# A change to a kernel

A Trainium2 kernel in Tile for eight cores. Each change is traced through the code before it is run; then its result is given, and at the end why.

## The inputs

From the reference program:

~~~python
kernel_name = 'mk_seq_postln_d1_jaxref_r4_318cc2'
_drawn_inputs = setup_float32
def setup_float32(seed: int=0):
    np.random.seed(seed)
    _w = jnp.asarray
    def _L0_attn_setup():
        import jax, jax.numpy as jnp
        import numpy as np
        key = jax.random.key(0)
        ks = jax.random.split(key, 5)
        B, S, D = (1, 1024, 512)
        H, Dh = (16, 128)
        scale = 1.0 / np.sqrt(D).astype(np.float32)
        return {'x': jax.random.normal(ks[0], (B, S, D), dtype=jnp.float32), 'W_K': jax.random.normal(ks[1], (H, Dh, D), dtype=jnp.float32) * scale, 'W_Q': jax.random.normal(ks[2], (H, Dh, D), dtype=jnp.float32) * scale, 'W_V': jax.random.normal(ks[3], (H, Dh, D), dtype=jnp.float32) * scale, 'W_O': jax.random.normal(ks[4], (D, H * Dh), dtype=jnp.float32) * scale}
    _L0_attn_in = _L0_attn_setup()
    def _L0_ffn_setup():
        import jax, jax.numpy as jnp
        import numpy as np
        B, T = (1, 128)
        DIM = 512
        MOE_INTER = 352
        N_EXPERTS = 64
        TOPK = 6
        N_SHARED = 2
        SHARED_INTER = N_SHARED * MOE_INTER
        CAPACITY = 128
        ROUTE_SCALE = 1.0
        key = jax.random.key(0)
        ks = jax.random.split(key, 8)
        def w(k, shape, fan_in):
            return jax.random.normal(k, shape, jnp.float32) * fan_in ** (-0.5)
        return {'x': jax.random.normal(ks[0], (B, T, DIM), jnp.float32), 'gate_w': w(ks[1], (N_EXPERTS, DIM), DIM), 'w1': w(ks[2], (N_EXPERTS, MOE_INTER, DIM), DIM), 'w2': w(ks[3], (N_EXPERTS, DIM, MOE_INTER), MOE_INTER), 'w3': w(ks[4], (N_EXPERTS, MOE_INTER, DIM), DIM), 'sw1': w(ks[5], (SHARED_INTER, DIM), DIM), 'sw2': w(ks[6], (DIM, SHARED_INTER), SHARED_INTER), 'sw3': w(ks[7], (SHARED_INTER, DIM), DIM)}
    _L0_ffn_in = _L0_ffn_setup()
    _d = {'L0_attn_x': _L0_attn_in['x'], 'L0_attn_W_K': _L0_attn_in['W_K'], 'L0_attn_W_Q': _L0_attn_in['W_Q'], 'L0_attn_W_V': _L0_attn_in['W_V'], 'L0_attn_W_O': _L0_attn_in['W_O'], 'L0_ffn_gate_w': _L0_ffn_in['gate_w'], 'L0_ffn_w1': _L0_ffn_in['w1'], 'L0_ffn_w2': _L0_ffn_in['w2'], 'L0_ffn_w3': _L0_ffn_in['w3'], 'L0_ffn_sw1': _L0_ffn_in['sw1'], 'L0_ffn_sw2': _L0_ffn_in['sw2'], 'L0_ffn_sw3': _L0_ffn_in['sw3']}
    _x0 = _d['L0_attn_x']
    _d['L0_attn_x'] = jax.random.normal(jax.random.fold_in(jax.random.key(0), 1), (1, 2048, 512), dtype=_x0.dtype)
    del _x0
    return _d
def setup_float32(seed=0):
    import zlib
    import numpy as np
    out = dict(_drawn_inputs(seed))
    spreads = {}
    factors = {}
    for name, (base, spread) in spreads.items():
        noise = np.random.default_rng([zlib.crc32(name.encode()), seed]).standard_normal(out[name].shape)
        drawn = base * np.exp(spread * noise) if base else spread * noise
        out[name] = jnp.asarray(drawn.astype(out[name].dtype))
    for name, factor in factors.items():
        out[name] = (out[name] * factor).astype(out[name].dtype)
    return out
def setup_inputs():
    return {k: jnp.asarray(v).astype(jnp.bfloat16) for k, v in setup_float32(0).items()}
~~~

## The kernel

This version passes the check below. Parts that the changes do not touch are left out, as marked.

~~~python
import concourse.bass as bass
import concourse.tile as tile
from concourse import mybir
from concourse.kernels.custom_comms.operand import get_peer_info
from concourse.libnrt import ArmIdentity, PhysicalAddress, logical_to_physical_core_id
AX = ("core_a", "core_b", "hbm")
BF = mybir.dt.bfloat16
F32 = mybir.dt.float32
I32 = mybir.dt.int32
U32 = mybir.dt.uint32
ACT = mybir.ActivationFunctionType
OP = mybir.AluOpType
AXX = mybir.AxisListType.X
ET = mybir.EngineType
SAFE_LO, SAFE_HI = 1e-20, 1e30
RG = [list(range(8))]
# ... lines 17 to 29 left out
def root_routes():
    routes, incs = {}, {}
    for k in range(128):
# ... lines 33 to 37 left out
        if rank:
            incs[root] = incs.get(root, 0) + bin(peer.peer_dma_mask).count("1")
    return routes, incs
def kernel(tc, ins, outs):
# ... lines 42 to 45 left out
    WK, WQ, WV, WO = (ins["L0_attn_W_" + s] for s in "KQVO")
    GW, W1, W2, W3, SW1, SW2, SW3 = (
# ... lines 48 to 52 left out
    with ExitStack() as st:
        cst = st.enter_context(tc.tile_pool(name="cst", bufs=1))
        ps_b = st.enter_context(tc.tile_pool(name="ps_b", bufs=5, space=bass.MemoryType.PSUM))
        ps_z = st.enter_context(tc.tile_pool(name="ps_z", bufs=3, space=bass.MemoryType.PSUM))
        dr = st.enter_context(tc.tile_pool(name="dr", bufs=1, space=bass.MemoryType.DRAM))
        wk = st.enter_context(tc.tile_pool(name="wk", bufs=1))
        wn = st.enter_context(tc.tile_pool(name="wn", bufs=3))
        pp = st.enter_context(tc.tile_pool(name="pp", bufs=5))
        ident = cst.tile([128, 128], BF, name="ident")
# ... lines 62 to 67 stand in the diff
            if evac_n[0] % 2:
# ... lines 69 to 91 stand in the diff
        Xd = dr.tile([2048, 512], BF, name="Xd")
        Pd = dr.tile([2176, 512], BF, name="Pd")
        triu = cst.tile([128, 128], BF, name="triu")
        nc.gpsimd.memset(triu[:], 1.0)
        nc.gpsimd.affine_select(out=triu[:], in_=triu[:], compare_op=OP.is_ge, fill=0.0, base=0,
                                pattern=[[1, 128]], channel_multiplier=-1)
        mhalf = cst.tile([128, 1], F32, name="mhalf")
        nc.gpsimd.memset(mhalf[:], -0.5)
        onef = cst.tile([128, 1], F32, name="onef")
        nc.gpsimd.memset(onef[:], 1.0)
        ones = cst.tile([128, 128], BF, name="ones")
        nc.gpsimd.memset(ones[:], 1.0)
        io16 = cst.tile([128, 16], F32, name="io16")
        nc.gpsimd.iota(io16[:], pattern=[[1, 16]], base=0, channel_multiplier=0, allow_small_or_imprecise_dtypes=True)
        tok2 = cst.tile([128, 2], F32, name="tok2")
        nc.gpsimd.iota(tok2[:], pattern=[[1, 2]], base=0, channel_multiplier=2, allow_small_or_imprecise_dtypes=True)
        qpos = cst.tile([128, 16], F32, name="qpos")
        nc.gpsimd.iota(qpos[:], pattern=[[128, 16]], base=0, channel_multiplier=1, allow_small_or_imprecise_dtypes=True)
        t256 = cst.tile([128, 8, 64], BF, name="t256")
# ... lines 111 to 123 stand in the diff
                                    pattern=[[-1, 16]], channel_multiplier=1)
        wT = cst.tile([128, 3, 4, 256], BF, name="wT")
        for j in range(3):
            t = ps_b.tile([128, 4, 256], BF, name="tr", tag="b")
            for h in range(2):
                for dk in range(4):
                    nc.tensor.transpose(t[:, dk, h * 128:(h + 1) * 128], wq_ns[j][:, h, dk * 128:(dk + 1) * 128], ident[:])
            evac(wT[:, j, :, :], t[:])
        xTs = [cst.tile([128, 4, 1024], BF, name="xT%d" % i, tag="big%d" % (2 + i)) for i in range(2)]
        def xpose(tt):
            t = ps_b.tile([128, 4, 256], BF, name="tr", tag="b")
            for a in range(2):
                for dk in range(4):
                    nc.tensor.transpose(t[:, dk, a * 128:(a + 1) * 128], x_sbs[tt // 4][:, 2 * (tt % 4) + a, dk * 128:(dk + 1) * 128], ident[:])
            evac(xTs[tt // 4][:, :, (tt % 4) * 256:(tt % 4 + 1) * 256], t[:])
        qT = cst.tile([128, 2, 2048], BF, name="qT", tag="big5")
        kT = cst.tile([128, 2, 2048], BF, name="kT", tag="big6")
        v1 = cst.tile([128, 16, 2, 129], BF, name="v1", tag="big7")
        nc.vector.memset(v1[:, :, :, 128:129], 1.0)
        def qkv_units(g, dve_only=False):
            ev = nc.vector.tensor_copy if dve_only else evac
            def qk(j, dst, h):
                m = ps_b.tile([128, 512], F32, name="mm", tag="b")
                for dk in range(4):
                    nc.tensor.matmul(m[:], lhsT=wT[:, j, dk, h * 128:(h + 1) * 128],
                                     rhs=xTs[g // 2][:, dk, (g % 2) * 512:(g % 2 + 1) * 512], start=dk == 0, stop=dk == 3)
                ev(dst[:, h, g * 512:(g + 1) * 512], m[:])
            def vv(tp):
                m = ps_b.tile([128, 2, 256], F32, name="mm", tag="b")
                for a in range(2):
                    t = g * 4 + tp * 2 + a
                    for dk in range(4):
                        nc.tensor.matmul(m[:, a, :], lhsT=xTs[t // 8][:, dk, (t % 8) * 128:(t % 8 + 1) * 128], rhs=wT[:, 2, dk, :],
                                         start=dk == 0, stop=dk == 3)
                t0 = g * 4 + tp * 2
                ev(v1[:, t0:t0 + 2, :, 0:128], m[:].rearrange("p a (h e) -> p a h e", h=2))
            return [lambda j=j, dst=dst, h=h: qk(j, dst, h) for h in range(2) for j, dst in ((0, qT), (1, kT))] + \
                [lambda tp=tp: vv(tp) for tp in range(2)]
        SC = 1.0 / float(128.0) ** 0.5
        zTs = [cst.tile([128, 8, 2, 128], BF, name="zT%d" % c, tag="zT%d" % c) for c in range(2)]
        rsums = [cst.tile([128, 2, 8], F32, name="rsum%d" % c) for c in range(2)]
        flags = {}
        def guard_flag(c):
            ok = wk.tile([128, 2, 16], F32, name="ok")
            okc = wk.tile([128, 1], F32, name="okc")
            rs = rsums[c][:].rearrange("p h t -> p (h t)")
            nc.vector.tensor_scalar(ok[:, 0, :], rs, SAFE_LO, None, op0=OP.is_ge)
            nc.vector.scalar_tensor_tensor(ok[:, 1, :], rs, SAFE_HI, ok[:, 0, :], op0=OP.is_le, op1=OP.mult, accum_out=okc[:])
            m = ps_b.tile([128, 512], F32, name="mm", tag="b")
            nc.tensor.matmul(m[0:1, 0:1], lhsT=okc[:], rhs=onef[:], start=True, stop=True)
            flags[c] = cst.tile([1, 1], I32, name="cnt%d" % c)
            nc.vector.tensor_copy(flags[c][:], m[0:1, 0:1])
        def guard(c):
            v = nc.values_load(flags[c][:], min_val=0, max_val=2048)
            with tc.If(v < 2048):
                for h in range(2):
                    with tc.For_i(0, 8, 1) as qt:
                        safe_attn(c, h, qt)
        def safe_attn(c, h, qt):
            nch = 2 * c + 2
            mx = wk.tile([128, 4], F32, name="mx")
# ... lines 185 to 191 stand in the diff
                nc.tensor.matmul(s[:], lhsT=qT[:, h, bass.ds(qt * 128 + c * 1024, 128)], rhs=kT[:, h, j * 512:(j + 1) * 512],
                                 start=True, stop=True)
                nc.gpsimd.iota(mk, pattern=[[1, 512]], base=j * 512, channel_multiplier=0, allow_small_or_imprecise_dtypes=True)
                nc.vector.tensor_scalar(mk, mk, thr[:], -3e38, op0=OP.is_gt, op1=OP.mult)
                nc.vector.tensor_tensor(r, s[:], mk, op=OP.add)
            for j in range(nch):
                scores(j)
                nc.vector.tensor_reduce(mx[:, j:j + 1], r, axis=AXX, op=OP.max)
            nc.vector.tensor_reduce(nb[:], mx[:, 0:nch], axis=AXX, op=OP.max)
            z = ps_z.tile([128, 2, 256], F32, name="z", tag="z")
            for j in range(nch):
                scores(j)
                nc.vector.tensor_scalar(r, r, nb[:], None, op0=OP.subtract)
                P = pp.tile([128, 512], BF, name="P")
                nc.scalar.activation(P[:], r, ACT.Exp, scale=SC)
                t = ps_b.tile([128, 4, 128], BF, name="tr", tag="b")
                for a in range(4):
                    nc.tensor.transpose(t[:, a, :], P[:, a * 128:(a + 1) * 128], ident[:])
                PT = pp.tile([128, 512], BF, name="P")
                nc.vector.tensor_copy(PT[:], t[:].rearrange("p a q -> p (a q)"))
                for a in range(4):
                    k = 4 * j + a
                    nc.tensor.matmul(z[:, 0, 0:129], lhsT=PT[:, a * 128:(a + 1) * 128], rhs=v1[:, k, h, :],
                                     start=k == 0, stop=k == 4 * nch - 1)
            nc.vector.reciprocal(nb[:], z[:, 0, 128:129])
            zn = pp.tile([128, 512], BF, name="P")
            nc.vector.tensor_scalar(zn[:, 0:128], z[:, 0, 0:128], nb[:], None, op0=OP.mult)
            t = ps_b.tile([128, 4, 128], BF, name="tr", tag="b")
            nc.tensor.transpose(t[:, 0, :], zn[:, 0:128], ident[:])
            nc.vector.tensor_copy(zTs[c][:, bass.ds(qt, 1), h, :], t[:, 0:1, :])
        def attention(groups, fillers, lead=2):
            tiles = []
            for g, h in groups:
                kts = list(range(4 * g, 4 * g + 4)) + list(range(4 * g))
                tiles += [(g, h, kt, kts) for kt in kts]
            Ps, zzs, late = {}, {}, {}
            def score(i):
                g, h, kt, kts = tiles[i]
                off = max(0, kt - 4 * g) * 128
                s = ps_b.tile([128, 512], F32, name="s", tag="b")
                nc.tensor.matmul(s[:, off:512], lhsT=kT[:, h, kt * 128:(kt + 1) * 128],
                                 rhs=qT[:, h, g * 512 + off:(g + 1) * 512], start=True, stop=True)
                P = Ps[i] = pp.tile([128, 512], BF, name="P")
                nc.scalar.activation(P[:, off:512], s[:, off:512], ACT.Exp, scale=SC)
                if kt >= 4 * g:
                    nc.gpsimd.affine_select(out=P[:, off:off + 128], in_=P[:, off:off + 128], compare_op=OP.is_ge,
                                            fill=0.0, base=0, pattern=[[1, 128]], channel_multiplier=-1)
            def pv(i):
                g, h, kt, kts = tiles[i]
                if kt == kts[0]:
                    zzs[g, h] = [ps_z.tile([128, 2, 256], F32, name="z", tag="z") for _ in range(2)]
                zz, P = zzs[g, h], Ps.pop(i)
                for qt in range(max(0, kt - 4 * g), 4):
                    last = kts[-1] if g > 0 else 4 * g + qt
                    nc.tensor.matmul(zz[qt // 2][:, qt % 2, 0:129], lhsT=P[:, qt * 128:(qt + 1) * 128], rhs=v1[:, kt, h, :],
                                     start=kt == 4 * g and qt % 2 == 0, stop=kt == last, skip_group_check=True)
                if kt == kts[-1]:
                    c = g // 2
                    zn = wk.tile([128, 4, 128], BF, name="zn", bufs=2)
                    for a in range(2):
                        rec = wk.tile([128, 2], F32, name="rec", bufs=2)
                        rs = rsums[c][:, h, (g % 2) * 4 + 2 * a:(g % 2) * 4 + 2 * a + 2]
                        nc.vector.tensor_copy(rs, zz[a][:, :, 128])
                        nc.vector.reciprocal(rec[:], rs)
                        nc.vector.tensor_tensor(zn[:, 2 * a:2 * a + 2, :], zz[a][:, :, 0:128],
                                                rec[:].unsqueeze(2).to_broadcast([128, 2, 128]), op=OP.mult)
                    def flip():
                        t = ps_b.tile([128, 4, 128], BF, name="tr", tag="b")
                        for qt in range(4):
                            nc.tensor.transpose(t[:, qt, :], zn[:, qt, :], ident[:])
                        r0 = (g % 2) * 4
                        nc.vector.tensor_copy(zTs[c][:, r0:r0 + 4, h, :], t[:])
                    late[min(i + 2, len(tiles) - 1)] = flip
# ... lines 265 to 315 stand in the diff
            nc.vector.bn_aggr(mv[:], stt[:])
            rs = wk.tile([128, 1], F32, name="rs")
# ... lines 318 to 327 stand in the diff
                cc.wait_inc(cc.sems[0], inc, acquire=[zr[:]])
        xbs = {}
        def oproj(c):
            zr = zrs[c]
            m = ps_b.tile([128, 512], F32, name="mm", tag="b")
            for s in range(8):
                for h in range(2):
                    nc.tensor.matmul(m[:], lhsT=zr[:, s, h, :], rhs=wpk[:, s, h * 512:(h + 1) * 512],
# ... lines 336 to 344 stand in the diff
                    remote_sem=cc.sems[0], repeat="R p f -> S p R f", exact_deps=True)
                cc.wait_inc(cc.sems[0], inc, acquire=[Xd[:]])
        Ges = {}
        Gs = {}
        def router_a(c):
            xb = xbs[c]
            t = ps_b.tile([128, 4, 128], BF, name="tr", tag="b")
            for dk in range(4):
                nc.tensor.transpose(t[:, dk, :], xb[:, dk * 128:(dk + 1) * 128], ident[:])
            nc.vector.tensor_copy(x1T[:, :, c, :], t[:])
        def router_b(c):
            m = ps_b.tile([128, 512], F32, name="mm", tag="b")
            for dk in range(4):
                nc.tensor.matmul(m[:, 0:64], lhsT=x1T[:, dk, c, :], rhs=gwT[:, dk, :], start=dk == 0, stop=dk == 3)
            lg = wk.tile([128, 64], F32, name="lg")
            nc.vector.tensor_copy(lg[:], m[:, 0:64])
            t8 = wk.tile([128, 8], F32, name="t8")
            nc.vector.max(t8[:], lg[:])
            nm = wk.tile([128, 1], F32, name="nm")
            nc.vector.tensor_scalar(nm[:], t8[:, 0:1], -1.0, None, op0=OP.mult)
            ex = wk.tile([128, 64], F32, name="ex")
            sm = wk.tile([128, 1], F32, name="sm")
            nc.scalar.activation(ex[:], lg[:], ACT.Exp, bias=nm[:], accum_out=sm[:])
            rc = wk.tile([128, 1], F32, name="rc")
            nc.vector.reciprocal(rc[:], sm[:])
            nc.vector.tensor_scalar(ex[:], ex[:], rc[:], 1e-30, op0=OP.mult, op1=OP.max)
            G = wk.tile([128, 64], BF, name="G")
            nc.vector.scalar_tensor_tensor(G[:], lg[:], t8[:, 5:6], ex[:], op0=OP.is_ge, op1=OP.mult)
            Gs[c] = G
        def router_c(c):
            G = Gs[c]
            m = ps_b.tile([128, 512], BF, name="tr", tag="b")
            nc.tensor.transpose(m[0:64, 0:128], G[:], ident[:])
            GT = wk.tile([64, 128], BF, name="GT")
            nc.vector.tensor_copy(GT[:], m[0:64, 0:128])
            Ge = Ges[c] = wk.tile([8, 8, 128], BF, name="Ge")
            with tc.collective(replica_groups=RG, shared_outs=[Ge[:]], sems=1, stream="g%d" % c) as cc:
                inc = cc.remote_dma_broadcast_einops(Ge[:], GT[:], remote_sem=cc.sems[0],
                                                     rearrange="R (S e) t -> S e R t")
                cc.wait_inc(cc.sems[0], inc, acquire=[Ge[:]])
        def slots(c):
            Ge = Ges[c]
            m = ps_b.tile([128, 512], BF, name="tr", tag="b")
# ... lines 388 to 394 left out
            m = ps_b.tile([128, 512], F32, name="mm", tag="b")
# ... lines 396 to 402 left out
            for T in range(7):
                k = 7 - T
                nc.tensor.matmul(m[:, (T + 1) * 8:64], lhsT=ones[:], start=False, stop=T == 6, skip_group_check=True,
                                 rhs=M[:, T * 8:(T + 1) * 8].unsqueeze(1).to_broadcast([128, k, 8]))
            pf = wk.tile([128, 64], F32, name="pf")
            nc.vector.tensor_scalar(pf[:], M[:], -4096.0, 4095.0, op0=OP.mult, op1=OP.add)
            pi = wk.tile([128, 64], I32, name="pi")
            nc.vector.tensor_tensor(pi[:], pf[:], m[:, 0:64], op=OP.add)
# ... lines 411 to 414 left out
            B = wk.tile([128, 8, 4, 64], BF, name="B%d" % c, bufs=1)
            B0 = B[:, :, 0, :].rearrange("p t (e l) -> p t e l", e=8)
            nc.vector.tensor_tensor(B0, lo[:].rearrange("p (t e) -> p t e", t=8).unsqueeze(3).to_broadcast([128, 8, 8, 8]),
                                    io16[:, 0:8].unsqueeze(1).unsqueeze(1).to_broadcast([128, 8, 8, 8]), op=OP.is_equal)
            A = wk.tile([128, 64, 16], BF, name="A%d" % c, bufs=1)
            nc.vector.tensor_tensor(A[:], hi[:].unsqueeze(2).to_broadcast([128, 64, 16]),
                                    io16[:].unsqueeze(1).to_broadcast([128, 64, 16]), op=OP.is_equal)
            nc.vector.tensor_scalar(B[:, :, 1, :], B[:, :, 0, :], tok2[:, c:c + 1], None, op0=OP.mult)
            nc.gpsimd.tensor_tensor(B[:, :, 2, :], B[:, :, 0, :], t256[:], op=OP.mult)
# ... lines 424 to 433 stand in the diff
            a1 = wn.tile([128, 2, 2, 512], BF, name="a1")
            a3 = wn.tile([96, 2, 512], BF, name="a3")
            a2 = wn.tile([128, 4, 352], BF, name="a2")
            for w, W in enumerate((W1, W3)):
                nc.sync.dma_start(out=a1[:, w, :, :], in_=W[e, 0:256, :].rearrange("(a p) d -> p a d", p=128))
                nc.sync.dma_start(out=a3[:, w, :], in_=W[e, 256:352, :])
            nc.sync.dma_start(out=a2[:], in_=W2[e].rearrange("(a p) i -> p a i", p=128))
            tE = {}
            def views():
                if not tE:
                    w = cst.tile([128, 4352], BF, name="wE%d" % e, tag="big%d" % e)
                    tE[0] = w13T[e] = w[:, 0:2816].rearrange("p (w k i) -> p w k i", w=2, k=4)
                    tE[1] = w2T[e] = w[:, 2816:4352].rearrange("p (c d) -> p c d", c=3)
                return tE[0], tE[1]
            def up(w):
                t = ps_b.tile([128, 4, 256], BF, name="tr", tag="b")
                for a in range(2):
                    for dk in range(4):
                        nc.tensor.transpose(t[:, dk, a * 128:(a + 1) * 128], a1[:, w, a, dk * 128:(dk + 1) * 128], ident[:])
                ev(views()[0][:, w, :, 0:256], t[:])
            def up_rest():
                t = ps_b.tile([128, 2, 4, 96], BF, name="tr", tag="b")
                for w in range(2):
                    for dk in range(4):
                        nc.tensor.transpose(t[:, w, dk, :], a3[:, w, dk * 128:(dk + 1) * 128], ident[0:96, 0:96])
                ev(views()[0][:, :, :, 256:352], t[:])
            def down():
                t = ps_b.tile([128, 2, 512], BF, name="tr", tag="b")
                for ic in range(2):
                    for a in range(4):
                        nc.tensor.transpose(t[:, ic, a * 128:(a + 1) * 128], a2[:, a, ic * 128:(ic + 1) * 128], ident[:])
                ev(views()[1][:, 0:2, :], t[:])
            def down_rest():
                t = ps_b.tile([128, 512], BF, name="tr", tag="b")
                for a in range(4):
                    nc.tensor.transpose(t[0:96, a * 128:(a + 1) * 128], a2[:, a, 256:352], ident[:])
                ev(views()[1][0:96, 2, :], t[0:96, :])
            return [lambda: up(0), lambda: up(1), up_rest, down, down_rest]
        def wexp(e):
            for u in wexp_units(e):
                u()
        base = cst.tile([128, 2, 512], F32, name="base", tag="zT1")
        hs = cst.tile([88, 8, 256], BF, name="hs", tag="zT0")
        def shared_h(c, s2):
            m1 = ps_b.tile([128, 2, 2, 128], F32, name="mm", tag="b")
            for a in range(2):
                for w in range(2):
                    for dk in range(4):
                        o = 1024 + w * 352 + dk * 88
                        nc.tensor.matmul(m1[0:88, w, a, :], lhsT=wpk[:, 2 * s2 + a, o:o + 88], rhs=x1T[:, dk, c, :],
                                         start=dk == 0, stop=dk == 3)
            sg = wk.tile([88, 2, 128], F32, name="sg", bufs=2)
            nc.scalar.activation(sg[:], m1[0:88, 0, :, :], ACT.Silu)
            nc.vector.tensor_tensor(hs[:, 2 * s2:2 * s2 + 2, c * 128:(c + 1) * 128], sg[:], m1[0:88, 1, :, :], op=OP.mult)
        def shared_out(c):
            m = ps_b.tile([128, 512], F32, name="mm", tag="b")
            for s in range(8):
                nc.tensor.matmul(m[:], lhsT=hs[:, s, c * 128:(c + 1) * 128], rhs=wpk[0:88, s, 1728:2240],
                                 start=s == 0, stop=s == 7)
# ... lines 493 to 554 stand in the diff
        for v in range(4):
            nc.tensor.matmul(m[:, v * 8:(v + 1) * 8], lhsT=L[:, v, :, :].rearrange("p h l -> p (h l)"),
# ... lines 557 to 566 stand in the diff
        nc.vector.scalar_tensor_tensor(ids[:], nv[:], dump[:], idf[:], op0=OP.mult, op1=OP.add)
        xgs = []
        for e in range(8):
            xg = wk.tile([128, 512], BF, name="xg", bufs=8)
            nc.gpsimd.indirect_dma_start(out=xg[:], out_offset=None, in_=Xd[:],
                                         in_offset=bass.IndirectOffsetOnAxis(ap=idg[:, e:e + 1], axis=0))
            xgs.append(xg)
        xes, hhs = {}, {}
        def exp_in(e):
            t = ps_b.tile([128, 4, 128], BF, name="tr", tag="b")
            for dk in range(4):
                nc.tensor.transpose(t[:, dk, :], xgs[e][:, dk * 128:(dk + 1) * 128], ident[:])
            xes[e] = wk.tile([128, 4, 128], BF, name="xe", bufs=3)
            nc.vector.tensor_copy(xes[e][:], t[:])
        def exp_up(e):
            hh = [ps_z.tile([128, 3, 128], F32, name="hh", tag="z") for _ in range(2)]
            for w in range(2):
                for ic in range(3):
                    n = 128 if ic < 2 else 96
                    for dk in range(4):
                        nc.tensor.matmul(hh[w][0:n, ic, :], lhsT=w13T[e][:, w, dk, ic * 128:ic * 128 + n], rhs=xes[e][:, dk, :],
                                         start=dk == 0, stop=dk == 3)
# ... lines 589 to 595 left out
            m = ps_b.tile([128, 512], F32, name="mm", tag="b")
# ... lines 597 to 603 left out
        with tc.manual_schedule(engines={ET.PE}):
# ... lines 605 to 617 left out
        with tc.collective(replica_groups=RG, shared_outs=[pr], shared_ins=[Pd[0:2048, :]], sems=2, stream="p") as cc:
            for hf in range(2):
                pp_ = pr[64 * hf:64 * hf + 64, :]
                inc = cc.remote_dma_broadcast_einops(pp_, Pv[hf], remote_sem=cc.sems[hf], reduce="R S p f -> S p f", op=OP.add)
                cc.wait_inc(cc.sems[hf], inc, acquire=[pp_], acquire_for_writing=[Pd[0:2048, :]])
        with tc.collective(replica_groups=RG, shared_outs=[oe], sems=2, stream="o") as cc:
            for hf in range(2):
                P = slice(64 * hf, 64 * hf + 64)
# ... lines 626 to 639 left out
                for arm in tc.SwitchCoreId([ET.Pool, ET.SP, ET.Activation], n=128):
                    rank, root = send_to[int(arm)]
                    if rank:
                        cc.remote_dma(oe[P, rank, :], ob[P, :], remote_sem=cc.sems[hf], pid=root.peer_pid,
                                      routing_id=root.peer_routing_id, dma_engine_mask=root.peer_dma_mask)
                    else:
                        cc.wait_entry_barrier(synchronizes=[oe[P, :, :]])
                        nc.gpsimd.tensor_copy(oe[P, 0, :], ob[P, :])
                        cc.wait_inc(cc.sems[hf], incs[int(arm)], acquire=[oe[P, 1:8, :]])
# ... lines 649 to 652 left out
~~~

## The check

Each version is built for the chip and then run in the instruction-level simulator with its race detector on. The run must end, and the outputs must be finite and agree with the reference within bounds. A version can fail by a data race, a semaphore race, a deadlock, NaN or inf, wrong values, a read of memory that it has not written, or a refusal by the build. The simulator fills memory that was never written with NaN and refuses most reads of bytes that still belong to an earlier tile. Tile gives a tile its slot at its first write; tiles of one tag take their slots in the order in which the code first writes them, while other ready work may be reordered; a deadlock over slots is found when the kernel is built. The race detector takes semaphore waits and drains, with what follows from them, as order. Queue order serves between TensorE's matmuls and transposes, except in the row-tile case below; on another engine it does not order a compute instruction's write after an earlier compute instruction's read, whatever the distance. It also counts as data races, when nothing orders them, two engines on one PSUM bank and 32-partition quadrant, reads included; two matmuls from different row tiles of one tiling mode into one bank and quadrant; and two Pool instructions in which different Q7 cores both read or both write the same 16 partitions, the cores being counted from each operand's start partition. A wait on an engine's compute instruction covers its earlier compute instructions. Most reads of SBUF or PSUM bytes last written under another tensor's name are refused, padding included.

## Change 1, to the kernel above

~~~diff
--- before.py
+++ after.py
@@ -62,6 +62,9 @@
         nc.gpsimd.memset(ident[:], 1.0)
         nc.gpsimd.affine_select(out=ident[:], in_=ident[:], compare_op=OP.is_equal, fill=0.0, base=0,
                                 pattern=[[-1, 128]], channel_multiplier=1)
+        warm = cst.tile([1, 1], F32, name="warm")
+        nc.vector.memset(warm[:], 0.0)
+        nc.scalar.activation(warm[:], warm[:], ACT.Exp)
         evac_n = [0]
         def evac(o, i):
             evac_n[0] += 1
@@ -69,23 +72,29 @@
                 nc.vector.tensor_copy(o, i)
             else:
                 nc.scalar.copy(o, i)
-        wq_ns = []
-        for j, W in enumerate((WQ, WK, WV)):
-            wq_ns.append(wn.tile([128, 2, 512], BF, name="wq_n%d" % j, tag="a1"))
-            (nc.scalar if j % 2 == 0 else nc.sync).dma_start(out=wq_ns[j][:], in_=W.rearrange("h p d -> p h d"))
+        wq_ns = [wn.tile([128, 2, 512], BF, name="wq_n%d" % j, tag="a1") for j in range(3)]
         x_sbs = [cst.tile([128, 8, 512], BF, name="x_sb%d" % i, tag="big%d" % i) for i in range(2)]
-        for j in range(8):
-            (nc.scalar if j % 2 else nc.sync).dma_start(out=x_sbs[j // 4][:, 2 * (j % 4):2 * (j % 4) + 2, :],
-                              in_=x[256 * j:256 * (j + 1), :].rearrange("(t p) d -> p t d", p=128))
+        def load_w(eng, j):
+            eng.dma_start(out=wq_ns[j][:], in_=(WQ, WK, WV)[j].rearrange("h p d -> p h d"))
+        def load_x(eng, j):
+            eng.dma_start(out=x_sbs[j // 4][:, 2 * (j % 4):2 * (j % 4) + 2, :],
+                          in_=x[256 * j:256 * (j + 1), :].rearrange("(t p) d -> p t d", p=128))
+        load_w(nc.sync, 0)
+        load_w(nc.scalar, 1)
+        load_x(nc.sync, 0)
+        load_x(nc.scalar, 1)
+        load_w(nc.sync, 2)
+        for j in range(2, 8):
+            load_x(nc.sync, j)
         wo_n = wn.tile([128, 4, 256], BF, name="wo_n", tag="a3")
-        nc.scalar.dma_start(out=wo_n[:], in_=WO.rearrange("(a p) f -> p a f", p=128))
+        nc.sync.dma_start(out=wo_n[:], in_=WO.rearrange("(a p) f -> p a f", p=128))
         s1_n = wn.tile([88, 2, 512], BF, name="s1_n", tag="a3")
-        nc.scalar.dma_start(out=s1_n[:, 0, :], in_=SW1[:, :])
-        nc.scalar.dma_start(out=s1_n[:, 1, :], in_=SW3[:, :])
+        nc.sync.dma_start(out=s1_n[:, 0, :], in_=SW1[:, :])
+        nc.sync.dma_start(out=s1_n[:, 1, :], in_=SW3[:, :])
         s2_n = wn.tile([128, 4, 88], BF, name="s2_n", tag="a2")
-        nc.scalar.dma_start(out=s2_n[:], in_=SW2.rearrange("(a p) f -> p a f", p=128))
+        nc.sync.dma_start(out=s2_n[:], in_=SW2.rearrange("(a p) f -> p a f", p=128))
         gw_n = wn.tile([64, 512], BF, name="gw_n", tag="a2")
-        nc.scalar.dma_start(out=gw_n[:], in_=GW[:, :])
+        nc.sync.dma_start(out=gw_n[:], in_=GW[:, :])
         x_own = cst.tile([128, 2, 512], BF, name="x_own", tag="x_own")
         for c in range(2):
             nc.sync.dma_start(out=x_own[:, c, :], in_=x[bass.ds(pid * 128 + c * 1024, 128), :])
@@ -111,13 +120,13 @@
         nc.gpsimd.iota(t256[:], pattern=[[256, 8], [0, 64]], base=0, channel_multiplier=0, allow_small_or_imprecise_dtypes=True)
         dump = cst.tile([128, 1], F32, name="dump")
         nc.gpsimd.iota(dump[:], pattern=[[0, 1]], base=2048, channel_multiplier=1, allow_small_or_imprecise_dtypes=True)
-        bd = cst.tile([128, 8, 8], F32, name="bd")
+        bd = cst.tile([128, 8, 8], BF, name="bd")
         nc.gpsimd.memset(bd[:], 1.0)
         nc.gpsimd.affine_select(out=bd[:], in_=bd[:], compare_op=OP.is_ge, fill=0.0, base=0,
                                 pattern=[[-16, 8], [0, 8]], channel_multiplier=1)
         nc.gpsimd.affine_select(out=bd[:], in_=bd[:], compare_op=OP.is_ge, fill=0.0, base=15,
                                 pattern=[[16, 8], [0, 8]], channel_multiplier=-1)
-        hm = cst.tile([128, 16], F32, name="hm")
+        hm = cst.tile([128, 16], BF, name="hm")
         nc.gpsimd.memset(hm[:], 0.0)
         for e in range(8):
             nc.gpsimd.affine_select(out=hm[:], in_=hm[:], compare_op=OP.not_equal, fill=1.0, base=-16 * e,
@@ -185,7 +194,7 @@
             nb = wk.tile([128, 1], F32, name="nb")
             thr = wk.tile([128, 1], F32, name="thr")
             nc.vector.tensor_copy(thr[:], qpos[:, bass.ds(qt + c * 8, 1)])
-            rm = wk.tile([128, 2, 512], F32, name="rm", tag="zr")
+            rm = wk.tile([128, 2, 512], F32, name="rm", tag="B1", bufs=1)
             r, mk = rm[:, 0, :], rm[:, 1, :]
             def scores(j):
                 s = ps_b.tile([128, 512], F32, name="s", tag="b")
@@ -265,51 +274,49 @@
             for i in range(-lead, len(tiles)):
                 if i + lead < len(tiles):
                     score(i + lead)
+                for f in fillers.get(i, ()):
+                    f()
                 if i >= 0:
                     pv(i)
-                    for f in fillers.get(i, ()):
-                        f()
                     if i in late:
                         late.pop(i)()
             for i in sorted(k for k in fillers if k >= len(tiles)):
                 for f in fillers[i]:
                     f()
-        for g in range(2):
-            xpose(2 * g)
-            xpose(2 * g + 1)
-            for u in qkv_units(g):
-                u()
         pk = cst.tile([128, 2240], BF, name="pk", tag="pk")
-        nc.gpsimd.memset(pk[:, 1728:2240], 0.0)
-        for a2 in range(1):
+        wpk = cst.tile([128, 8, 2240], BF, name="wpk", tag="wpk")
+        gwT = cst.tile([128, 4, 64], BF, name="gwT")
+        def pk_wo():
             t = ps_b.tile([128, 2, 512], BF, name="tr", tag="b")
             for h in range(2):
                 for a in range(4):
                     nc.tensor.transpose(t[:, h, a * 128:(a + 1) * 128], wo_n[:, a, h * 128:(h + 1) * 128], ident[:])
-            evac(pk[:, 0:1024].rearrange("p (h d) -> p h d", h=2), t[:])
+            nc.vector.tensor_copy(pk[:, 0:1024].rearrange("p (h d) -> p h d", h=2), t[:])
+        def pk_s13():
             t = ps_b.tile([128, 2, 4, 88], BF, name="tr", tag="b")
             for w in range(2):
                 for dk in range(4):
                     nc.tensor.transpose(t[:, w, dk, :], s1_n[:, w, dk * 128:(dk + 1) * 128], ident[0:88, 0:88])
-            evac(pk[:, 1024:1728].rearrange("p (w k i) -> p w k i", w=2, k=4), t[:])
+            nc.vector.tensor_copy(pk[:, 1024:1728].rearrange("p (w k i) -> p w k i", w=2, k=4), t[:])
+        def pk_s2():
             t = ps_b.tile([128, 512], BF, name="tr", tag="b")
             for a in range(4):
                 nc.tensor.transpose(t[0:88, a * 128:(a + 1) * 128], s2_n[:, a, :], ident[:])
-            evac(pk[0:88, 1728:2240], t[0:88, :])
-        wpk = cst.tile([128, 8, 2240], BF, name="wpk", tag="wpk")
-        with tc.collective(replica_groups=RG, shared_outs=[wpk[:]], sems=1, stream="w") as cc:
-            inc = cc.remote_dma_broadcast_einops(wpk[:], pk[:], remote_sem=cc.sems[0], repeat="R p f -> S p R f")
-            cc.wait_inc(cc.sems[0], inc, acquire=[wpk[:]])
-        gwT = cst.tile([128, 4, 64], BF, name="gwT")
-        t = ps_b.tile([128, 4, 64], BF, name="tr", tag="b")
-        for dk in range(4):
-            nc.tensor.transpose(t[:, dk, :], gw_n[:, dk * 128:(dk + 1) * 128], ident[0:64, 0:64])
-        evac(gwT[:], t[:])
+            nc.gpsimd.memset(pk[:, 1728:2240], 0.0)
+            nc.vector.tensor_copy(pk[0:88, 1728:2240], t[0:88, :])
+            with tc.collective(replica_groups=RG, shared_outs=[wpk[:]], sems=1, stream="w") as cc:
+                inc = cc.remote_dma_broadcast_einops(wpk[:], pk[:], remote_sem=cc.sems[0], repeat="R p f -> S p R f")
+                cc.wait_inc(cc.sems[0], inc, acquire=[wpk[:]])
+        def pk_gw():
+            t = ps_b.tile([128, 4, 64], BF, name="tr", tag="b")
+            for dk in range(4):
+                nc.tensor.transpose(t[:, dk, :], gw_n[:, dk * 128:(dk + 1) * 128], ident[0:64, 0:64])
+            nc.vector.tensor_copy(gwT[:], t[:])
         x1 = cst.tile([128, 2, 512], F32, name="x1", tag="pk")
         x1T = cst.tile([128, 4, 2, 128], BF, name="x1T")
         ABs = []
         Ms = []
-        def layernorm(dst, src, tag):
+        def layernorm(dst, dst2, src):
             stt = wk.tile([128, 6], F32, name="st")
             nc.vector.bn_stats(stt[:], src)
             mv = wk.tile([128, 2], F32, name="mv")
@@ -318,10 +325,12 @@
             nc.vector.tensor_scalar(rs[:], mv[:, 1:2], 1e-5, None, op0=OP.add)
             nc.gpsimd.tensor_tensor(rs[:], rs[:], mhalf[:], op=OP.pow)
             nc.vector.tensor_scalar(dst, src, mv[:, 0:1], rs[:], op0=OP.subtract, op1=OP.mult)
+            nc.vector.tensor_scalar(dst2, src, mv[:, 0:1], rs[:], op0=OP.subtract, op1=OP.mult)
         zrs = {}
         def send_z(c):
             zr = zrs[c] = wk.tile([128, 8, 2, 128], BF, name="zr")
             with tc.collective(replica_groups=RG, shared_outs=[zr[:]], sems=1, stream="z%d" % c) as cc:
+                guard(c)
                 inc = cc.remote_dma_broadcast_einops(
                     zr[:].rearrange("p r h t -> p r (h t)"), zTs[c][:].rearrange("p s h t -> p s (h t)"),
                     remote_sem=cc.sems[0], rearrange="R p S f -> S p R f")
@@ -336,9 +345,8 @@
                                      start=s == 0 and h == 0, stop=s == 7 and h == 1)
             r = wk.tile([128, 512], F32, name="res")
             nc.vector.tensor_tensor(r[:], m[:], x_own[:, c, :], op=OP.add)
-            layernorm(x1[:, c, :], r[:], "a%d" % c)
             xb = xbs[c] = wk.tile([128, 512], BF, name="xb")
-            nc.vector.tensor_copy(xb[:], x1[:, c, :])
+            layernorm(xb[:], x1[:, c, :], r[:])
             with tc.collective(replica_groups=RG, shared_outs=[Xd[:]], sems=1, stream="x%d" % c) as cc:
                 inc = cc.remote_dma_broadcast_einops(
                     Xd[:].rearrange("(r p c) f -> p r c f", p=128, c=2)[:, :, c, :], xb[:],
@@ -424,10 +432,19 @@
             nc.gpsimd.tensor_tensor(B[:, :, 3, :].rearrange("p t (e l) -> p t e l", e=8), B0,
                                     Gt[:].rearrange("p (t e) -> p t e", t=8).unsqueeze(3).to_broadcast([128, 8, 8, 8]), op=OP.mult)
             ABs.append((A, B))
-        zero = wk.tile([128, 512], BF, name="xg", bufs=8)
-        nc.gpsimd.memset(zero[:], 0.0)
-        nc.sync.dma_start(out=Pd[:].rearrange("(a p) f -> p a f", p=128),
-                          in_=zero[:].unsqueeze(1).to_broadcast([128, 17, 512]))
+        mi = {}
+        def index_sums(c):
+            if c == 0:
+                mi[0] = ps_b.tile([128, 512], F32, name="mm", tag="b")
+            A, B = ABs[c]
+            for T in range(8):
+                nc.tensor.matmul(mi[0][:, 0:256], lhsT=A[:, T * 8:(T + 1) * 8, :].rearrange("p e h -> p (e h)"),
+                                 rhs=B[:, T, :, :].rearrange("p v l -> p (v l)"), start=c + T == 0, stop=c == 1 and T == 7)
+        def zero_Pd():
+            zero = wk.tile([128, 512], BF, name="xg", bufs=8)
+            nc.gpsimd.memset(zero[:], 0.0)
+            nc.sync.dma_start(out=Pd[:].rearrange("(a p) f -> p a f", p=128),
+                              in_=zero[:].unsqueeze(1).to_broadcast([128, 17, 512]))
         w13T, w2T = {}, {}
         def wexp_units(e, dve_only=False):
             ev = nc.vector.tensor_copy if dve_only else evac
@@ -493,62 +510,66 @@
             nc.vector.tensor_tensor(base[:, c, :], m[:], x1[:, c, :], op=OP.add)
         manual = {"engines": {ET.PE}}
         fill = {}
-        units = [lambda tt=tt: xpose(tt) for tt in (4, 5)] + qkv_units(2, True) + [lambda tt=tt: xpose(tt) for tt in (6, 7)] + \
-            qkv_units(3, True)
-        for n, u in enumerate(units[:-3]):
-            fill.setdefault(1 + (n * 7) // 4, []).append(u)
+        def put(i, fs, step=1.0):
+            for n, f in enumerate(fs):
+                fill.setdefault(int(i + n * step), []).append(f)
+        def X(tt):
+            return lambda: xpose(tt)
+        put(-2, [X(2), X(3)] + qkv_units(1), 0.9)
+        put(6, [pk_wo, pk_s13, pk_s2, pk_gw], 1)
+        put(7, [X(4), X(5)] + qkv_units(2, True), 1.75)
+        put(22, [X(6), X(7)])
+        put(27, [lambda: guard_flag(0)])
+        put(28, qkv_units(3, True), 2.5)
+        put(31, [lambda: send_z(0), zero_Pd])
+        put(32, wexp_units(0, True), 2)
+        put(43, wexp_units(1, True), 2)
+        put(48, [lambda: oproj(0)])
+        put(54, wexp_units(2, True), 2)
+        put(58, [lambda: router_a(0)])
+        put(61, [lambda: router_b(0)])
+        put(65, wexp_units(3, True), 2)
+        put(70, [lambda: router_c(0)])
         with tc.manual_schedule(**manual):
-            attention([(0, 0), (0, 1), (1, 0), (1, 1)], fill)
-            guard_flag(0)
-            for u in units[-3:]:
+            xpose(0)
+            xpose(1)
+            for u in qkv_units(0):
                 u()
-        guard(0)
-        send_z(0)
-        fill = {}
-        n = 1
-        for e in range(4):
-            for u in wexp_units(e, True):
-                fill.setdefault(n, []).append(u)
-                n += 2
-        for i, f in ((18, oproj), (29, router_a), (32, router_b), (44, router_c)):
-            fill.setdefault(i, []).append(lambda f=f: f(0))
-        with tc.manual_schedule(**manual):
-            attention([(2, 0), (2, 1), (3, 0), (3, 1)], fill)
+            attention([(g, h) for g in range(4) for h in range(2)], fill)
             guard_flag(1)
             wexp(4)
-        guard(1)
         send_z(1)
         with tc.manual_schedule(**manual):
             slots(0)
             for i in range(4):
                 shared_h(0, i)
+            index_sums(0)
             shared_out(0)
+            oproj(1)
             wexp(5)
-            oproj(1)
-            wexp(6)
-            wexp(7)
+            u6 = wexp_units(6)
+            for u in u6[:2]:
+                u()
             router_a(1)
             router_b(1)
+            for u in u6[2:]:
+                u()
+            router_c(1)
             for i in range(3):
                 shared_h(1, i)
-            router_c(1)
+            slots(1)
             shared_h(1, 3)
             shared_out(1)
-            slots(1)
-        m = ps_b.tile([128, 512], F32, name="mm", tag="b")
-        n = 0
-        for c in range(2):
-            A, B = ABs[c]
-            for T in range(8):
-                nc.tensor.matmul(m[:, 0:256], lhsT=A[:, T * 8:(T + 1) * 8, :].rearrange("p e h -> p (e h)"),
-                                 rhs=B[:, T, :, :].rearrange("p v l -> p (v l)"), start=n == 0, stop=n == 15)
-                n += 1
-        Dm = wk.tile([128, 4, 8, 8], F32, name="Dm", bufs=1)
+            wexp(7)
+            index_sums(1)
+        m = mi[0]
+        Dm = wk.tile([128, 4, 8, 8], BF, name="Dm", bufs=1)
         nc.vector.tensor_tensor(Dm[:], m[:, 0:256].rearrange("p (v e l) -> p v e l", v=4, e=8),
                                 bd[:].unsqueeze(1).to_broadcast([128, 4, 8, 8]), op=OP.mult)
-        D = wk.tile([128, 4, 8], F32, name="D", bufs=1)
-        nc.vector.tensor_reduce(D[:], Dm[:].rearrange("p v e l -> p v l e"), axis=AXX, op=OP.add)
-        L = wk.tile([128, 4, 16, 8], F32, name="L", bufs=1, tag="res")
+        D = wk.tile([128, 4, 8], BF, name="D", bufs=1)
+        with nc.allow_low_precision("one nonzero term per sum, exact in bf16"):
+            nc.vector.tensor_reduce(D[:], Dm[:].rearrange("p v e l -> p v l e"), axis=AXX, op=OP.add)
+        L = wk.tile([128, 4, 16, 8], BF, name="L", bufs=1, tag="res")
         nc.vector.tensor_tensor(L[:], D[:].unsqueeze(2).to_broadcast([128, 4, 16, 8]),
                                 hm[:].unsqueeze(1).unsqueeze(3).to_broadcast([128, 4, 16, 8]), op=OP.mult)
         m = ps_b.tile([128, 512], F32, name="mm", tag="b")
@@ -557,10 +578,10 @@
                              rhs=bd[:, :, 0], start=True, stop=True)
         S = cst.tile([128, 4, 8], F32, name="S")
         nc.vector.tensor_copy(S[:].rearrange("p v e -> p (v e)"), m[:, 0:32])
+        idg = cst.tile([128, 8], U32, name="idg")
+        nc.vector.tensor_tensor(idg[:], S[:, 1, :], S[:, 2, :], op=OP.add)
         idf = wk.tile([128, 8], F32, name="idf")
         nc.vector.tensor_tensor(idf[:], S[:, 1, :], S[:, 2, :], op=OP.add)
-        idg = cst.tile([128, 8], U32, name="idg")
-        nc.vector.tensor_copy(idg[:], idf[:])
         nv = wk.tile([128, 8], F32, name="nv")
         nc.vector.tensor_scalar(nv[:], S[:, 0, :], -1.0, 1.0, op0=OP.mult, op1=OP.add)
         ids = cst.tile([128, 8], U32, name="ids")
~~~

### Trace

1. Hunks in order.
 - `warm` [1,1] F32: vector memset, then an in-place Exp.
 - `wq_ns`, `x_sbs`: loads moved between the sync and scalar queues; the remaining weight loads go to sync.
 - `bd`, `hm` become BF.
 - `rm` moves from tag "zr" to "B1".
 - `attention`: fillers run before `pv(i)`.
 - Packing becomes fillers `pk_wo`, `pk_s13`, `pk_s2` (with collective "w") and `pk_gw`.
 - `layernorm` writes two outputs; `guard(c)` moves into `send_z`'s collective; `oproj` writes `xb` directly.
 - `index_sums` holds `mi[0]` in a `ps_b` bank; `zero_Pd` becomes a filler.
 - One attention of 80 tiles replaces two; the tail is reordered.
 - `Dm`, `D`, `L` become BF; `idg` is written straight from the add.

2. Tile numbers. Groups (0,h) have 4 tiles, (1,h) 8, (2,h) 12, (3,h) 16. The starts are 0, 4, 8, 16, 24, 36, 48, 64, and the end is 80. `score(i + lead)` runs before the fillers of i, so group 1 is first scored at i=6, group 2 at 22 and group 3 at 46.

3. Does every q, k, v unit come before its use? `put(-2, ..., 0.9)` gives int(-2), int(-1.1)=-1, int(-0.2)=0, 0, 1, 2, 3, 4. `X(2)`, `X(3)` land at -2 and -1, and the six units of g=1 at 0 to 4, before 6. The loop starts at -2, so no key is skipped. `put(7, ..., 1.75)` gives 7, 8, 10, 12, 14, 15, 17, 19, before 22. `X(6)`, `X(7)` land at 22 and 23; `put(28, ..., 2.5)` gives 28, 30, 33, 35, 38, 40, before 46. `score(0)` at -2 follows the explicit `qkv_units(0)`. The largest key, 73 from `wexp_units(3)`, is below 80.

4. Does the guard see finished sums and zT? Group (1,1) ends at i=23, where `nc.vector.tensor_copy(rs, zz[a][:, :, 128])` fills the last of `rsums[0]`. Its `flip` is at 25, `guard_flag(0)` at 27, `send_z(0)` at 31. For c=1 the last flip is `min(81, 79)` = 79, popped in that trip, and `guard_flag(1)` follows the loop.

5. Is there room for `safe_attn` in mid-attention at i=31? Group (2,0) holds two z tiles of `ps_z` (bufs=3) and the safe path needs one: three. For tag "P" (bufs=5), P31, P32 and P33 are live because `pv(31)` comes after the fillers. The safe loop needs `P` and `PT`: five. The next `P` can take the old `P` slot once its transposes finish, since `PT` is the copy that the z matmuls read; `zn` does likewise. `ps_b` holds no long-lived tile then, because `mi[0]` is first written much later. Both pools are exactly full, but no cycle appears.

6. Why must `rm` leave "zr"? `zr` is the collective's shared output, and `guard` now sits inside that collective; both on one single slot would overlap. The new tag "B1" has 8*4*64*2 = 4096 bytes from `B`, and `rm` needs 2*512*4 = 4096. `B` under B1 is first written in `slots(1)`, which comes after `send_z(1)`, so the uses are successive.

7. Could the `If` inside manual PE order wait on sync DMAs written earlier? `wexp_units(0..3)` issue their loads when `put` is evaluated. The fourth "a1" (bufs=3) needs expert 0's release, made by `up(1)` at 34, after the `If`. Slots are granted at first write and other ready work may be reordered, so that DMA can be placed after the `If`; nothing inside the `If` reads it. "a3" for expert 1 needs `wo_n` released at 6; "a2" for expert 1 needs `s2_n` at 8. All these come from PE work that does not depend on the loads. How the builder treats an `If` within a collective and a manual schedule is not decided by printed lines; the "o" collective does contain `SwitchCoreId` control flow.

8. "big" tags. wE0 (big0) at 32 follows `X(3)` at -1. wE1 at 43 follows `X(7)` at 23. wE2 at 54 follows `qkv_units(1)` at 4. wE3 at 65 follows `qkv_units(3)` at 40. wE5, wE6 and wE7 replace qT, kT and v1 after `send_z(1)`, hence after the last guard. Every reuse goes forward in code order.

9. `pk` and `x1` share tag "pk", and `x1 = cst.tile(...)` is called before `pk` is written. The slot goes at first write: `pk` at i=6, `x1` in `oproj(0)` at 48. `wpk` is sent at 8, so the order holds. Rows 88..127 of `pk[:, 1728:2240]` are zeroed by the memset in `pk_s2` before the copy to 0:88; Tile orders the overlapping writes across Pool and Vector. `gwT` is written at 9 and read at 61.

10. Single-slot work tiles. `zr`: sent at 31, read by `oproj(0)` at 48, refilled in `send_z(1)`. `xb`: read by `router_a(0)` at 58, rewritten in `oproj(1)`. `Ge`: written from 70, read by `slots(0)`, refilled in `router_c(1)` after it. `hs` (zT0) and `base` (zT1) are written after both sends. Collectives come in the same order on all cores, and no send waits on a later PE step of a peer.

11. `mi[0]` across other work. `start=c + T == 0` clears its bank once; the Trainium skill's PSUM page says a later `first_mm` clears only its own bank and quadrants, and live tiles do not share a bank. The other tiles rotate through four slots. `stop` falls at c=1, T=7, and the reader `Dm` follows. A0 and B0 have their own tags and survive until `index_sums(0)`.

12. Is BF wide enough for the index values? The planes are a one, `tok2` (2p+c, at most 255), 256*T (at most 1792) and a gate already in BF. Each is exact in 8 significant bits if a slot has a single entry, which the masks intend. `D` sums one nonzero term, under `allow_low_precision`. `L` and `bd` are now both BF, so the matmul operands agree; PSUM output stays F32. `idg` gets 2p+c+256*T as an F32 sum converted on write, the same integer as through `idf`.

13. `layernorm` reads the same `src`, `mv` and `rs` for both outputs; `xb` is rounded once, as by the old copy. `warm` is written by the memset before the Exp reads it. Its space is tiny, and `bd`, `hm`, `Dm`, `L` shrink. The zero tile precedes the eight `xg` tiles in an 8-slot tag and frees after its DMA into Pd.

14. Weighing: no printed line breaks an order, a slot or a value. The riskiest new access is `guard(0)` at i=31 inside a collective and a manual schedule, with both "P" and "z" full to the last slot; `tag="B1", bufs=1` and the exact counts of step 5 close it. The remaining risk is a build-time deadlock there. The forecast is a pass.

Verdict before the run: it passes the check (chance of passing: 70 in 100).

### Result

The version deadlocked.

~~~text
concourse.bass_interp.DeadlockException: Deadlock detected!
Tile zr_1845 (needed by I-1847, InstRemoteDMABroadcastHostgenTriggerAnt from kernel.py::332) is waiting for a slot of tag 'zr' (without tag= or offset=, a tile's tag is its name) of pool 'wk' (bufs=1); all of that tag's slots are held by zr_878.
Tile Ge_2427 (needed by I-2429, InstRemoteDMABroadcastHostgenTriggerAnt from kernel.py::389) is waiting for a slot of tag 'Ge' (without tag= or offset=, a tile's tag is its name) of pool 'wk' (bufs=1); all of that tag's slots are held by Ge_1676.
Tile a1_278 (needed by I-281, InstDMACopy from kernel.py::455) is waiting for a slot of tag 'a1' (without tag= or offset=, a tile's tag is its name) of pool 'wn' (bufs=3); all of that tag's slots are held by a1_254, a1_262, a1_270.
Tile a3_279 (needed by I-282, InstDMACopy from kernel.py::456) is waiting for a slot of tag 'a3' (without tag= or offset=, a tile's tag is its name) of pool 'wn' (bufs=3); all of that tag's slots are held by a3_255, a3_263, a3_271.
Tile a2_280 (needed by I-285, InstDMACopy from kernel.py::457) is waiting for a slot of tag 'a2' (without tag= or offset=, a tile's tag is its name) of pool 'wn' (bufs=3); all of that tag's slots are held by a2_256, a2_264, a2_272.
Tile P_934 (needed by I-896, BassTileConditionalBlock from kernel.py::187) is waiting for a slot of tag 'P' (without tag= or offset=, a tile's tag is its name) of pool 'pp' (bufs=5); only 3 of that tag's slots are held (by P_854, P_862, P_876), but this control-flow block can't start until as many are free as its body uses.
If the tiles on a line above must be live at the same time, raise bufs= for their tag or give some of them another tag.
Core 0, ins I-1047, InstRemoteDMABroadcastHostgenTriggerAnt from kernel.py::334 deadlocked waiting for instruction I-971, InstTensorCopy from kernel.py::230 to complete in instruction I-1047
[cut]
~~~

## Trying a fix

The `P_934` line says that conditional block I-896 needs free "P" slots for its body, while three of five are held. `send_z(0)` runs `guard(0)` as a filler at i=31. `score(33)` has come, `pv(31)` has not: P31, P32 and P33 stay live, and manual PE order puts their readers behind the block. For c=0 the body makes P, PT, P, PT, zn per `h`: likely all five slots are required, and step 5 counted only two. The fillers moved into attention set this off. The core 0 line is the broadcast waiting for the safe copy I-971; the message is cut afterwards. The body also wants "z", with two of three held by group (2,0). A repair needs slots free at both guards: A0 and A1 are unused until `slots(0)`, and "b" drains.

~~~diff
--- before.py
+++ after.py
@@ -208,14 +208,14 @@
                 nc.vector.tensor_reduce(mx[:, j:j + 1], r, axis=AXX, op=OP.max)
             nc.vector.tensor_reduce(nb[:], mx[:, 0:nch], axis=AXX, op=OP.max)
-            z = ps_z.tile([128, 2, 256], F32, name="z", tag="z")
+            z = ps_b.tile([128, 2, 256], F32, name="z", tag="b")
             for j in range(nch):
                 scores(j)
                 nc.vector.tensor_scalar(r, r, nb[:], None, op0=OP.subtract)
-                P = pp.tile([128, 512], BF, name="P")
+                P = wk.tile([128, 512], BF, name="P", tag="A0", bufs=1)
                 nc.scalar.activation(P[:], r, ACT.Exp, scale=SC)
                 t = ps_b.tile([128, 4, 128], BF, name="tr", tag="b")
                 for a in range(4):
                     nc.tensor.transpose(t[:, a, :], P[:, a * 128:(a + 1) * 128], ident[:])
-                PT = pp.tile([128, 512], BF, name="P")
+                PT = wk.tile([128, 512], BF, name="PT", tag="A1", bufs=1)
                 nc.vector.tensor_copy(PT[:], t[:].rearrange("p a q -> p (a q)"))
                 for a in range(4):
@@ -224,5 +224,5 @@
                                      start=k == 0, stop=k == 4 * nch - 1)
             nc.vector.reciprocal(nb[:], z[:, 0, 128:129])
-            zn = pp.tile([128, 512], BF, name="P")
+            zn = wk.tile([128, 512], BF, name="zn_s", tag="A0", bufs=1)
             nc.vector.tensor_scalar(zn[:, 0:128], z[:, 0, 0:128], nb[:], None, op0=OP.mult)
             t = ps_b.tile([128, 4, 128], BF, name="tr", tag="b")
~~~

The block no longer asks for "P" or "z". A0 and A1 hold 2048 bytes each against 1024 needed, so space does not grow. Inside the body z keeps one "b" bank and s and t rotate through four. The block may need all five banks; every earlier one is freed by ScalarE or VectorE work that waits for no later matmul. A further fault could hide behind the deadlock, in the `If` within the collective or in the reordered tail. Chance of passing: 77 in 100.

The patched version passed the check.

The run confirms that the guard block builds at trip 31 and that no further fault follows; the patched version was not run on a chip. It does not prove the `z` hunk, which no run tested alone, nor that the block needs all five slots. Nor does it show that the values computed in the patched body are right, since that body is executed only where `v < 2048` and nothing printed says that it was. The patch cures the fault for the check. It gives up the safe path's rotation through five "P" slots: A0 and A1 have one each.

## Why change 1 failed

The deciding rule comes from the message: a control-flow block cannot start until as many slots are free as its body uses. The demand is that of the whole block, and here the slots are freed only by `pv(31)` to `pv(33)`, which stand behind it in the manual PE order.

In the kernel before the change `guard(0)` stood between the two `attention` calls, after every `pv` of the first call had been issued.

On a chip. The build stops while the instructions are being ordered, so no program exists and nothing reaches a chip.

The trace in hindsight. Step 5 reached the place and counted the three live tiles correctly. It then let the body work with two slots: "The next `P` can take the old `P` slot once its transposes finish". That assumes slots are handed out tile by tile as the body runs. The tiles that the body makes, five per `h` for c=0, had to be held against two free slots, with `pv(31)` behind the block. That showed the risk before the run.

The same step counted one `z`, though the Python loop `for h in range(2)` makes two such tiles in the body, against one free slot. Whether that count would have blocked was not run on its own.

Step 14 leaned on step 5's "exact counts" to close the riskiest access, and named `tag="B1", bufs=1`, which concerns `rm` and not the full tags. It did name a build-time deadlock there as the remaining risk. Step 7 followed DMA slots around the block but never asked what the block itself needs in order to start.

To carry over. When a change moves an `If` or loop block into the middle of a software pipeline with a fixed engine order, count the slots of every tag its body uses against those free at that point, as a whole-block demand, and check that the holders' releases are not queued behind the block.
